# A change to a kernel

A Trainium2 kernel in Tile for eight cores. Each change is traced through the code before it is run; then its result is given, and at the end why.

## The inputs

From the reference program:

~~~python
kernel_name = 'mk_sandwich_d1_jaxref_r8_6a41fa'
~~~

The reference program's inputs, by name, type and shape, before any split over the cores:

~~~text
L0_attn_x: bfloat16 [16, 256, 128]
L0_attn_w_q: bfloat16 [128, 128]
L0_attn_b_q: bfloat16 [128]
L0_attn_w_k: bfloat16 [128, 128]
L0_attn_b_k: bfloat16 [128]
L0_attn_w_v: bfloat16 [128, 128]
L0_attn_b_v: bfloat16 [128]
L0_attn_w_o: bfloat16 [128, 128]
L0_attn_b_o: bfloat16 [128]
L0_ffn_gate_w: bfloat16 [32, 128]
L0_ffn_e_bias: bfloat16 [32]
L0_ffn_up_w: bfloat16 [32, 64, 128]
L0_ffn_down_w: bfloat16 [32, 128, 64]
L0_ffn_shared_up_w: bfloat16 [256, 128]
L0_ffn_shared_down_w: bfloat16 [128, 256]
~~~

## The kernel

This version passes the check below.

~~~python
from concourse import mybir
from concourse.masks import make_identity
AF = mybir.ActivationFunctionType
ALU = mybir.AluOpType
BF = mybir.dt.bfloat16
F32 = mybir.dt.float32
RS8 = 1.0 / (8.0 ** 0.5)
def input_shard_spec():
    return {"L0_attn_x": (("core_a", "core_b", "hbm"), None, None)}
def kernel(tc, ins, outs):
    nc = tc.nc
    out = outs[0]
    with (
        tc.sbuf_pool(name="const", bufs=1) as cp,
        tc.sbuf_pool(name="work", bufs=2) as wp,
        tc.sbuf_pool(name="pts", bufs=4) as pp4,
        tc.psum_pool(name="ps_s", bufs=2) as ps_s,
        tc.psum_pool(name="ps_m", bufs=2) as ps_m,
        tc.psum_pool(name="ps_t", bufs=1) as ps_t,
        tc.psum_pool(name="ps_a", bufs=1) as ps_a,
    ):
        ident = cp.tile([128, 128], BF, name="ident")
        make_identity(nc, ident[:])
        eps = cp.tile([128, 1], F32, name="eps")
        nc.vector.memset(eps[:], 1e-5)
        nc.scalar.preload_act_table_set("natural_log_exp_and_others")
        x = cp.tile([128, 2, 2, 128], BF, name="x")
        nc.sync.dma_start(out=x[:], in_=ins["L0_attn_x"].rearrange("b (p tt) d -> p b tt d", tt=2))
        w4 = cp.tile([128, 4, 128], BF, name="w4")
        nc.scalar.dma_start(out=w4[:, 0, :], in_=ins["L0_attn_w_q"][:, :])
        nc.sync.dma_start(out=w4[:, 1, :], in_=ins["L0_attn_w_k"][:, :])
        brow = cp.tile([1, 2, 128], BF, name="brow")
        bias_pad = cp.tile([1, 2, 128], BF, name="bias_pad")
        nc.scalar.dma_start(out=brow[:, 0, :], in_=ins["L0_attn_b_q"][:].unsqueeze(0))
        nc.sync.dma_start(out=brow[:, 1, :], in_=ins["L0_attn_b_k"][:].unsqueeze(0))
        nc.sync.dma_start(out=w4[:, 2, :], in_=ins["L0_attn_w_v"][:, :])
        nc.gpsimd.dma_start(out=bias_pad[:, 0, :], in_=ins["L0_attn_b_v"][:].unsqueeze(0))
        nc.gpsimd.dma_start(out=bias_pad[:, 1, :], in_=ins["L0_attn_b_o"][:].unsqueeze(0))
        nc.gpsimd.dma_start(out=w4[:, 3, :], in_=ins["L0_attn_w_o"][:, :])
        gate_n = cp.tile([32, 128], BF, name="gate_n")
        nc.gpsimd.dma_start(out=gate_n[:], in_=ins["L0_ffn_gate_w"][:, :])
        ebias = cp.tile([128, 32], BF, name="ebias")
        nc.gpsimd.dma_start(out=ebias[:], in_=ins["L0_ffn_e_bias"][:].partition_broadcast(128))
        sup_n = cp.tile([128, 2, 128], BF, name="sup_n")
        nc.gpsimd.dma_start(out=sup_n[:], in_=ins["L0_ffn_shared_up_w"].rearrange("(c p) d -> p c d", p=128))
        sdn_n = cp.tile([128, 256], BF, name="sdn_n")
        nc.gpsimd.dma_start(out=sdn_n[:], in_=ins["L0_ffn_shared_down_w"][:, :])
        up_n = cp.tile([128, 16, 128], BF, name="up_n")
        dn_n = cp.tile([128, 32, 64], BF, name="dn_n")
        upv = ins["L0_ffn_up_w"].rearrange("(c two) i d -> (two i) c d", two=2)
        dnv = ins["L0_ffn_down_w"].rearrange("e h i -> h e i")
        for k in range(2):
            nc.sync.dma_start(out=up_n[:, 8 * k:8 * k + 8, :], in_=upv[:, 8 * k:8 * k + 8, :])
        for k in range(2):
            nc.sync.dma_start(out=dn_n[:, 16 * k:16 * k + 16, :], in_=dnv[:, 16 * k:16 * k + 16, :])
        onesrow = cp.tile([1, 128], BF, name="onesrow")
        nc.vector.memset(onesrow[:], 1.0)
        mhalf = cp.tile([128, 4], F32, name="mhalf")
        nc.vector.memset(mhalf[:], -0.5)
        WqA = cp.tile([128, 4, 32], BF, name="WqA")
        WqB = cp.tile([128, 4, 32], BF, name="WqB")
        WkA = cp.tile([128, 3, 4, 32], BF, name="WkA")
        WkB = cp.tile([128, 4, 32], BF, name="WkB")
        WvT = cp.tile([128, 128], BF, name="WvT")
        WoT = cp.tile([128, 128], BF, name="WoT")
        for t in (WqA, WqB, WkA, WkB):
            nc.vector.memset(t[:], 0.0)
        brp = cp.tile([1, 6, 4, 32], BF, name="brp")
        nc.vector.memset(brp[:], 0.0)
        for j in range(3):
            nc.vector.memset(brp[:, 2 + j, :, 24 + j:25 + j], 1.0)
        nc.vector.memset(brp[:, 5, :, 8:9], 1.0)
        Va = cp.tile([128, 4, 16, 9], BF, name="Va")
        nc.vector.memset(Va[:, :, :, 8:9], 1.0)
        def rstd_act(mv_var, n, tag):
            l = wp.tile([128, n], F32, name=f"ln_{tag}")
            nc.scalar.activation(out=l[:], in_=mv_var, func=AF.Ln, bias=eps[:], scale=1.0)
            r = wp.tile([128, n], F32, name=f"rs_{tag}")
            nc.scalar.activation(out=r[:], in_=l[:], func=AF.Exp, scale=-0.5)
            return r
        def rstd_pool(mv_var, n, tag):
            ve = wp.tile([128, n], F32, name=f"ve_{tag}")
            nc.vector.tensor_scalar_add(ve[:], mv_var, 1e-5)
            r = wp.tile([128, n], F32, name=f"rs_{tag}")
            nc.gpsimd.tensor_tensor(out=r[:], in0=ve[:], in1=mhalf[:, 0:n], op=ALU.pow)
            return r
        def stats(src_list, tag):
            n = len(src_list)
            mv = wp.tile([128, n, 2], F32, name=f"mv_{tag}")
            for i, s in enumerate(src_list):
                st = wp.tile([128, 6], F32, name=f"st_{tag}")
                nc.vector.bn_stats(out=st[:], in_=s)
                nc.vector.bn_aggr(out=mv[:, i, :], in_=st[:])
            return mv
        def tr_tile():
            return ps_t.tile([128, 8, 128], BF, name="tr")
        xn = cp.tile([128, 4, 128], BF, name="xn")
        xnT = [cp.tile([128, 256], BF, name=f"xnT{b}") for b in range(2)]
        def ln1(b):
            mv = stats([x[:, b, i, :] for i in range(2)], f"l1{b}")
            rstd = rstd_act(mv[:, :, 1], 2, f"l1{b}")
            for i in range(2):
                nc.vector.tensor_scalar(out=xn[:, 2 * b + i, :], in0=x[:, b, i, :], scalar1=mv[:, i, 0:1],
                                        scalar2=rstd[:, i:i + 1], op0=ALU.subtract, op1=ALU.mult)
        def ln1_t(b):
            xt = tr_tile()
            for i in range(2):
                nc.tensor.transpose(xt[:, i, :], xn[:, 2 * b + i, :], ident[:])
            nc.vector.tensor_copy(out=xnT[b][:], in_=xt[:, 0:2, :].rearrange("d i p -> d (i p)"))
        ln1(0)
        nc.vector.tensor_copy(out=brp[:, 0, :, 0:24], in_=brow[:, 0, 0:96].rearrange("o (g y) -> o g y", g=4))
        nc.vector.tensor_copy(out=brp[:, 1, :, 0:8], in_=brow[:, 0, 96:128].rearrange("o (g y) -> o g y", g=4))
        for j in range(3):
            nc.vector.tensor_copy(
                out=brp[:, 2 + j, :, 8 * j:8 * j + 8],
                in_=brow[:, 1, 0:96].rearrange("o (g j y) -> o g j y", g=4, j=3)[:, :, j, :])
        nc.vector.tensor_copy(out=brp[:, 5, :, 0:8], in_=brow[:, 1, 96:128].rearrange("o (g y) -> o g y", g=4))
        wt = ps_m.tile([128, 8, 128], BF, name="mm")
        for i in range(2):
            nc.tensor.transpose(wt[:, i, :], w4[:, i, :], ident[:])
        nc.scalar.activation(out=WqA[:, :, 0:24], in_=wt[:, 0, 0:96].rearrange("d (g y) -> d g y", g=4), func=AF.Copy)
        nc.scalar.activation(out=WqB[:, :, 0:8], in_=wt[:, 0, 96:128].rearrange("d (g y) -> d g y", g=4), func=AF.Copy)
        for j in range(3):
            nc.vector.tensor_copy(
                out=WkA[:, j, :, 8 * j:8 * j + 8],
                in_=wt[:, 1, 0:96].rearrange("d (g j y) -> d g j y", g=4, j=3)[:, :, j, :])
        nc.vector.tensor_copy(out=WkB[:, :, 0:8], in_=wt[:, 1, 96:128].rearrange("d (g y) -> d g y", g=4))
        bc_ps = ps_t.tile([128, 32], F32, name="tr")
        for i in range(6):
            nc.tensor.matmul(out=bc_ps[:, i:i + 1], lhsT=brp[:, i, :, :].rearrange("o g y -> o (g y)"),
                             rhs=onesrow[:, 0:1], start=True, stop=True)
        bcol = cp.tile([128, 6], F32, name="bcol")
        nc.vector.tensor_copy(out=bcol[:], in_=bc_ps[:, 0:6])
        ln1_t(0)
        QK = [[cp.tile([128, 256], BF, name=f"QK{i}_{b}") for i in range(6)] for b in range(2)]
        Wl = (WqA[:], WqB[:], WkA[:, 0], WkA[:, 1], WkA[:, 2], WkB[:])
        def proj(b, engines):
            for n, (i, e) in enumerate(zip((0, 2, 3, 4, 1, 5), engines)):
                pp = (ps_m if n % 2 else ps_t).tile([128, 256], F32, name="mm" if n % 2 else "tr")
                nc.tensor.matmul(out=pp[:], lhsT=Wl[i].rearrange("d g y -> d (g y)"), rhs=xnT[b][:], start=True, stop=True)
                if e == "v":
                    nc.vector.tensor_scalar_add(QK[b][i][:], pp[:], bcol[:, i:i + 1])
                else:
                    nc.scalar.activation(out=QK[b][i][:], in_=pp[:], func=AF.Identity, bias=bcol[:, i:i + 1], scale=1.0)
        def vproj(b):
            vp = ps_m.tile([128, 2, 128], F32, name="mm")
            for i in range(2):
                nc.tensor.matmul(out=vp[:, i, :], lhsT=onesrow[:], rhs=bias_pad[:, 0, :], start=True, stop=False)
                nc.tensor.matmul(out=vp[:, i, :], lhsT=xnT[b][:, 128 * i:128 * i + 128], rhs=WvT[:], start=False, stop=True)
            nc.vector.tensor_copy(out=Va[:, 2 * b:2 * b + 2, :, 0:8], in_=vp[:].rearrange("p i (h y) -> p i h y", h=16))
        def hidx(r, slot):
            return 3 * r + slot if slot < 3 else 12 + r
        o_tiles = {}
        def scores(u):
            b = u // 2
            Qs = (QK[b][0], QK[b][0], QK[b][0], QK[b][1])
            Ks = (QK[b][2], QK[b][3], QK[b][4], QK[b][5])
            pts = []
            for hf in range(2):
                for rp in range(2):
                    sp = ps_s.tile([128, 2, 2, 2, 128], F32, name="sc")
                    for st in range(2):
                        for si in range(2):
                            for ri in range(2):
                                r, slot = 2 * rp + ri, 2 * hf + si
                                nc.tensor.matmul(out=sp[:, ri, si, st, :], lhsT=Ks[slot][32 * r:32 * r + 32, 128 * st:128 * st + 128],
                                                 rhs=Qs[slot][32 * r:32 * r + 32, 128 * (u % 2):128 * (u % 2) + 128], start=True, stop=True)
                    pt = pp4.tile([128, 2, 2, 2, 128], BF, name="pt")
                    nc.scalar.activation(out=pt[:], in_=sp[:], func=AF.Exp, scale=RS8)
                    pts.append((hf, rp, pt))
            return pts
        def av(u, pts):
            b = u // 2
            o_ps = ps_a.tile([128, 16, 9], F32, name="o")
            for hf, rp, pt in pts:
                for ri in range(2):
                    for si in range(2):
                        h = hidx(2 * rp + ri, 2 * hf + si)
                        for st in range(2):
                            nc.tensor.matmul(out=o_ps[:, h, :], lhsT=pt[:, ri, si, st, :], rhs=Va[:, 2 * b + st, h, :],
                                             start=(st == 0), stop=(st == 1))
            return o_ps
        mine = cp.tile([128, 4, 128], BF, name="mine")
        def post(u, o_ps):
            rstd_f = rstd_act if u == 3 else rstd_pool
            rec = wp.tile([128, 16], F32, name="rec")
            nc.vector.reciprocal(rec[:], o_ps[:, :, 8])
            ob = wp.tile([128, 16, 8], BF, name="ob")
            nc.vector.tensor_tensor(out=ob[:], in0=o_ps[:, :, 0:8], in1=rec[:].unsqueeze(2).to_broadcast([128, 16, 8]), op=ALU.mult)
            ot = ps_t.tile([128, 128], BF, name="tr")
            nc.tensor.transpose(ot[:], ob[:].rearrange("p h y -> p (h y)"), ident[:])
            oT = wp.tile([128, 128], BF, name="oT")
            nc.vector.tensor_copy(out=oT[:], in_=ot[:])
            y = ps_t.tile([128, 128], F32, name="tr")
            nc.tensor.matmul(out=y[:], lhsT=onesrow[:], rhs=bias_pad[:, 1, :], start=True, stop=False)
            nc.tensor.matmul(out=y[:], lhsT=oT[:], rhs=WoT[:], start=False, stop=True)
            mv = stats([y[:]], "l2")
            rstd = rstd_f(mv[:, :, 1], 1, "l2")
            w = wp.tile([128, 128], F32, name="w")
            nc.vector.scalar_tensor_tensor(out=w[:], in0=y[:], scalar=rstd[:], in1=x[:, u // 2, u % 2, :], op0=ALU.mult, op1=ALU.add)
            sh = wp.tile([128, 1], F32, name="sh")
            nc.gpsimd.tensor_tensor(out=sh[:], in0=mv[:, :, 0], in1=rstd[:], op=ALU.mult)
            return w, sh
        def ffn(u, w, sh):
            rstd_f = rstd_act if u == 3 else rstd_pool
            mv = stats([w[:]], "l3")
            rstd = rstd_f(mv[:, :, 1], 1, "l3")
            hb = wp.tile([128, 128], BF, name="hb")
            nc.vector.tensor_scalar(out=hb[:], in0=w[:], scalar1=mv[:, 0, 0:1], scalar2=rstd[:], op0=ALU.subtract, op1=ALU.mult)
            ht = ps_t.tile([128, 128], BF, name="tr")
            nc.tensor.transpose(ht[:], hb[:], ident[:])
            hT = wp.tile([128, 128], BF, name="hT")
            nc.vector.tensor_copy(out=hT[:], in_=ht[:])
            lg = ps_t.tile([128, 32], F32, name="tr")
            nc.tensor.matmul(out=lg[:], lhsT=hT[:], rhs=gateT[:], start=True, stop=True)
            ab = wp.tile([128, 32], F32, name="ab")
            nc.scalar.activation(out=ab[:], in_=lg[:], func=AF.Abs)
            ea = wp.tile([128, 32], F32, name="ea")
            nc.scalar.activation(out=ea[:], in_=ab[:], func=AF.Exp, scale=-1.0)
            l0 = wp.tile([128, 32], F32, name="l0")
            nc.scalar.activation(out=l0[:], in_=ea[:], func=AF.Ln, bias=1.0, scale=1.0)
            nl = wp.tile([128, 32], F32, name="nl")
            nc.vector.scalar_tensor_tensor(out=nl[:], in0=lg[:], scalar=0.0, in1=l0[:], op0=ALU.min, op1=ALU.subtract)
            ss = wp.tile([128, 32], F32, name="ss")
            nc.scalar.activation(out=ss[:], in_=nl[:], func=AF.Exp, scale=0.5)
            sg = wp.tile([128, 32], F32, name="sg")
            nc.vector.tensor_tensor(out=sg[:], in0=ss[:], in1=ss[:], op=ALU.mult)
            sc = wp.tile([128, 8, 4], F32, name="scb")
            nc.vector.tensor_tensor(out=sc[:].rearrange("p g k -> p (g k)"), in0=sg[:], in1=ebias[:], op=ALU.add)
            mx = wp.tile([128, 8, 2], F32, name="mx")
            nc.vector.tensor_tensor(out=mx[:], in0=sc[:, :, 0:2], in1=sc[:, :, 2:4], op=ALU.max)
            g3 = wp.tile([128, 8, 3], F32, name="g3")
            nc.vector.tensor_tensor(out=g3[:, :, 1:3], in0=sc[:, :, 0:2], in1=sc[:, :, 2:4], op=ALU.add)
            nc.vector.tensor_tensor(out=g3[:, :, 0], in0=mx[:, :, 0], in1=mx[:, :, 1], op=ALU.add)
            gs = wp.tile([128, 8], F32, name="gs")
            nc.vector.tensor_reduce(out=gs[:], in_=g3[:], axis=mybir.AxisListType.X, op=ALU.max)
            g8 = wp.tile([128, 8], F32, name="g8")
            nc.vector.max(out=g8[:], in_=gs[:])
            mk = wp.tile([128, 32], F32, name="mk")
            nc.vector.scalar_tensor_tensor(out=mk[:].rearrange("p (g k) -> p g k", g=8),
                                           in0=gs[:].unsqueeze(2).to_broadcast([128, 8, 4]), scalar=g8[:, 3:4],
                                           in1=sc[:], op0=ALU.is_ge, op1=ALU.mult)
            t8 = wp.tile([128, 8], F32, name="t8")
            nc.vector.max(out=t8[:], in_=mk[:])
            sC = wp.tile([128, 32], F32, name="sC")
            nc.vector.scalar_tensor_tensor(out=sC[:], in0=mk[:], scalar=t8[:, 5:6], in1=ss[:], op0=ALU.is_ge, op1=ALU.mult)
            shp = ps_m.tile([128, 2, 128], F32, name="mm")
            for c in range(2):
                nc.tensor.matmul(out=shp[:, c, :], lhsT=supT[:, c, :], rhs=hT[:], start=True, stop=True)
            shr = wp.tile([128, 2, 128], BF, name="shr")
            nc.scalar.activation(out=shr[:], in_=shp[:], func=AF.Relu)
            shH = wp.tile([128, 2, 128], BF, name="shH")
            nc.gpsimd.tensor_tensor(out=shH[:], in0=shr[:], in1=shr[:], op=ALU.mult)
            g = wp.tile([128, 4, 512], BF, name="g")
            HT = wp.tile([128, 16, 128], BF, name="HT")
            for k in range(4):
                hp = ps_m.tile([128, 8, 64], F32, name="mm")
                nc.tensor.matmul(out=hp[:].rearrange("p e i -> p (e i)"), lhsT=hT[:],
                                 rhs=upT[:, 4 * k:4 * k + 4, :].rearrange("d c i -> d (c i)"), start=True, stop=True)
                nc.vector.scalar_tensor_tensor(out=g[:, k, :].rearrange("p (e i) -> p e i", e=8), in0=hp[:], scalar=0.0,
                                               in1=sC[:, 8 * k:8 * k + 8].unsqueeze(2).to_broadcast([128, 8, 64]),
                                               op0=ALU.max, op1=ALU.mult)
            wsel = wp.tile([128, 32], F32, name="wsel")
            ws = wp.tile([128, 1], F32, name="ws")
            nc.vector.scalar_tensor_tensor(out=wsel[:], in0=sC[:], scalar=1.0, in1=sC[:], op0=ALU.mult, op1=ALU.mult, accum_out=ws[:])
            wse = wp.tile([128, 1], F32, name="wse")
            nc.vector.tensor_scalar(out=wse[:], in0=ws[:], scalar1=1e-20, scalar2=0.4, op0=ALU.add, op1=ALU.mult)
            rw = wp.tile([128, 1], F32, name="rw")
            nc.vector.reciprocal(rw[:], wse[:])
            for k in range(2):
                t = tr_tile() if k == 0 else ps_m.tile([128, 8, 128], BF, name="mm")
                for c in range(8):
                    cc = 8 * k + c
                    nc.tensor.transpose(t[:, c, :], g[:, cc // 4, 128 * (cc % 4):128 * (cc % 4) + 128], ident[:])
                nc.scalar.activation(out=HT[:, 8 * k:8 * k + 8, :], in_=t[:], func=AF.Square)
            fs = ps_m.tile([128, 128], F32, name="mm")
            for c in range(2):
                nc.tensor.matmul(out=fs[:], lhsT=shH[:, c, :], rhs=sdnT[:, c, :], start=(c == 0), stop=(c == 1))
            fsb = wp.tile([128, 128], F32, name="fsb")
            nc.scalar.activation(out=fsb[:], in_=fs[:], func=AF.Copy)
            f = ps_m.tile([128, 128], F32, name="mm")
            for c in range(16):
                nc.tensor.matmul(out=f[:], lhsT=HT[:, c, :], rhs=dnT[:, c, :], start=(c == 0), stop=(c == 15))
            ft = wp.tile([128, 128], F32, name="ft")
            nc.vector.scalar_tensor_tensor(out=ft[:], in0=f[:], scalar=rw[:], in1=fsb[:], op0=ALU.mult, op1=ALU.add)
            x1 = wp.tile([128, 128], F32, name="x1")
            nc.vector.tensor_scalar(out=x1[:], in0=w[:], scalar1=sh[:], scalar2=None, op0=ALU.subtract)
            mv = stats([ft[:]], "l4")
            rstd = rstd_f(mv[:, :, 1], 1, "l4")
            z = wp.tile([128, 128], F32, name="z4")
            nc.vector.tensor_scalar(out=z[:], in0=ft[:], scalar1=mv[:, 0, 0:1], scalar2=rstd[:], op0=ALU.subtract, op1=ALU.mult)
            nc.vector.tensor_tensor(out=mine[:, u, :], in0=z[:], in1=x1[:], op=ALU.add)
        proj(0, "vavava")
        p0 = scores(0)
        wt2 = tr_tile()
        nc.tensor.transpose(wt2[:, 0, :], w4[:, 2, :], ident[:])
        nc.vector.tensor_copy(out=WvT[:], in_=wt2[:, 0, :])
        vproj(0)
        o0 = av(0, p0)
        ln1(1)
        ln1_t(1)
        proj(1, "vvvvvv")
        vproj(1)
        wt2 = tr_tile()
        nc.tensor.transpose(wt2[:, 0, :], w4[:, 3, :], ident[:])
        nc.vector.tensor_copy(out=WoT[:], in_=wt2[:, 0, :])
        upT = cp.tile([128, 16, 128], BF, name="upT")
        dnT = cp.tile([128, 16, 128], BF, name="dnT")
        supT = cp.tile([128, 2, 128], BF, name="supT")
        sdnT = cp.tile([128, 2, 128], BF, name="sdnT")
        gateT = cp.tile([128, 32], BF, name="gateT")
        t = tr_tile()
        for c in range(2):
            nc.tensor.transpose(t[:, c, :], sup_n[:, c, :], ident[:])
            nc.tensor.transpose(t[:, 2 + c, :], sdn_n[:, 128 * c:128 * c + 128], ident[:])
        nc.tensor.transpose(t[:, 4, 0:32], gate_n[:], ident[0:32, 0:32])
        nc.vector.tensor_copy(out=gateT[:], in_=t[:, 4, 0:32])
        nc.vector.tensor_copy(out=supT[:], in_=t[:, 0:2, :])
        nc.vector.tensor_copy(out=sdnT[:], in_=t[:, 2:4, :])
        for src, dst in ((up_n[:], upT), (dn_n[:].rearrange("h (c two) i -> h c (two i)", two=2), dnT)):
            for k in range(2):
                t = tr_tile()
                for c in range(8):
                    nc.tensor.transpose(t[:, c, :], src[:, 8 * k + c, :], ident[:])
                nc.vector.tensor_copy(out=dst[:, 8 * k:8 * k + 8, :], in_=t[:])
        w = post(0, o0)
        for u in range(4):
            ffn(u, *w)
            if u < 3:
                w = post(u + 1, av(u + 1, scores(u + 1)))
        every = cp.tile([128, 8, 512], BF, name="every")
        with tc.collective(replica_groups=[list(range(8))], shared_outs=[every[:]], sems=1) as cc:
            (recv,) = cc.sems
            inc = cc.remote_dma_broadcast_einops(every[:], mine[:].rearrange("p u d -> p (u d)"), remote_sem=recv, repeat="R p f -> S p R f")
            cc.wait_inc(recv, inc, acquire=[every[:]])
        for b in range(2):
            (nc.sync if b else nc.scalar).dma_start(out=out.rearrange("(r b) (p tt) d -> b p r (tt d)", b=2, tt=2)[b],
                              in_=every[:, :, 256 * b:256 * b + 256])
~~~

## The check

Each version is built for the chip and then run in the instruction-level simulator with its race detector on. The run must end, and the outputs must be finite and agree with the reference within bounds. A version can fail by a data race, a semaphore race, a deadlock, NaN or inf, wrong values, a read of memory that it has not written, or a refusal by the build. The simulator fills memory that was never written with NaN and refuses most reads of bytes that still belong to an earlier tile. Tile gives a tile its slot at its first write; tiles of one tag take their slots in the order in which the code first writes them, while other ready work may be reordered; a deadlock over slots is found when the kernel is built.

## Change 1, to the kernel above

~~~diff
--- before.py
+++ after.py
@@ -1,3 +1,4 @@
+import heapq
 from concourse import mybir
 from concourse.masks import make_identity
 AF = mybir.ActivationFunctionType
@@ -15,8 +16,7 @@
         tc.sbuf_pool(name="work", bufs=2) as wp,
         tc.sbuf_pool(name="pts", bufs=4) as pp4,
         tc.psum_pool(name="ps_s", bufs=2) as ps_s,
-        tc.psum_pool(name="ps_m", bufs=2) as ps_m,
-        tc.psum_pool(name="ps_t", bufs=1) as ps_t,
+        tc.psum_pool(name="ps_m", bufs=3) as ps_m,
         tc.psum_pool(name="ps_a", bufs=1) as ps_a,
     ):
         ident = cp.tile([128, 128], BF, name="ident")
@@ -80,7 +80,7 @@
             return r
         def rstd_pool(mv_var, n, tag):
             ve = wp.tile([128, n], F32, name=f"ve_{tag}")
-            nc.vector.tensor_scalar_add(ve[:], mv_var, 1e-5)
+            nc.gpsimd.tensor_scalar_add(ve[:], mv_var, 1e-5)
             r = wp.tile([128, n], F32, name=f"rs_{tag}")
             nc.gpsimd.tensor_tensor(out=r[:], in0=ve[:], in1=mhalf[:, 0:n], op=ALU.pow)
             return r
@@ -93,7 +93,7 @@
                 nc.vector.bn_aggr(out=mv[:, i, :], in_=st[:])
             return mv
         def tr_tile():
-            return ps_t.tile([128, 8, 128], BF, name="tr")
+            return ps_m.tile([128, 8, 128], BF, name="mm")
         xn = cp.tile([128, 4, 128], BF, name="xn")
         xnT = [cp.tile([128, 256], BF, name=f"xnT{b}") for b in range(2)]
         def ln1(b):
@@ -125,7 +125,7 @@
                 out=WkA[:, j, :, 8 * j:8 * j + 8],
                 in_=wt[:, 1, 0:96].rearrange("d (g j y) -> d g j y", g=4, j=3)[:, :, j, :])
         nc.vector.tensor_copy(out=WkB[:, :, 0:8], in_=wt[:, 1, 96:128].rearrange("d (g y) -> d g y", g=4))
-        bc_ps = ps_t.tile([128, 32], F32, name="tr")
+        bc_ps = ps_m.tile([128, 32], F32, name="mm")
         for i in range(6):
             nc.tensor.matmul(out=bc_ps[:, i:i + 1], lhsT=brp[:, i, :, :].rearrange("o g y -> o (g y)"),
                              rhs=onesrow[:, 0:1], start=True, stop=True)
@@ -136,12 +136,13 @@
         Wl = (WqA[:], WqB[:], WkA[:, 0], WkA[:, 1], WkA[:, 2], WkB[:])
         def proj(b, engines):
             for n, (i, e) in enumerate(zip((0, 2, 3, 4, 1, 5), engines)):
-                pp = (ps_m if n % 2 else ps_t).tile([128, 256], F32, name="mm" if n % 2 else "tr")
+                pp = ps_m.tile([128, 256], F32, name="mm")
                 nc.tensor.matmul(out=pp[:], lhsT=Wl[i].rearrange("d g y -> d (g y)"), rhs=xnT[b][:], start=True, stop=True)
                 if e == "v":
                     nc.vector.tensor_scalar_add(QK[b][i][:], pp[:], bcol[:, i:i + 1])
                 else:
                     nc.scalar.activation(out=QK[b][i][:], in_=pp[:], func=AF.Identity, bias=bcol[:, i:i + 1], scale=1.0)
+                yield
         def vproj(b):
             vp = ps_m.tile([128, 2, 128], F32, name="mm")
             for i in range(2):
@@ -150,12 +151,21 @@
             nc.vector.tensor_copy(out=Va[:, 2 * b:2 * b + 2, :, 0:8], in_=vp[:].rearrange("p i (h y) -> p i h y", h=16))
         def hidx(r, slot):
             return 3 * r + slot if slot < 3 else 12 + r
-        o_tiles = {}
-        def scores(u):
+        out_o = {}
+        def attention(u):
             b = u // 2
             Qs = (QK[b][0], QK[b][0], QK[b][0], QK[b][1])
             Ks = (QK[b][2], QK[b][3], QK[b][4], QK[b][5])
-            pts = []
+            o_ps = ps_a.tile([128, 16, 9], F32, name="o")
+            out_o[u] = o_ps
+            pend = None
+            def av(hf, rp, pt):
+                for ri in range(2):
+                    for si in range(2):
+                        h = hidx(2 * rp + ri, 2 * hf + si)
+                        for st in range(2):
+                            nc.tensor.matmul(out=o_ps[:, h, :], lhsT=pt[:, ri, si, st, :], rhs=Va[:, 2 * b + st, h, :],
+                                             start=(st == 0), stop=(st == 1))
             for hf in range(2):
                 for rp in range(2):
                     sp = ps_s.tile([128, 2, 2, 2, 128], F32, name="sc")
@@ -167,90 +177,115 @@
                                                  rhs=Qs[slot][32 * r:32 * r + 32, 128 * (u % 2):128 * (u % 2) + 128], start=True, stop=True)
                     pt = pp4.tile([128, 2, 2, 2, 128], BF, name="pt")
                     nc.scalar.activation(out=pt[:], in_=sp[:], func=AF.Exp, scale=RS8)
-                    pts.append((hf, rp, pt))
-            return pts
-        def av(u, pts):
-            b = u // 2
-            o_ps = ps_a.tile([128, 16, 9], F32, name="o")
-            for hf, rp, pt in pts:
-                for ri in range(2):
-                    for si in range(2):
-                        h = hidx(2 * rp + ri, 2 * hf + si)
-                        for st in range(2):
-                            nc.tensor.matmul(out=o_ps[:, h, :], lhsT=pt[:, ri, si, st, :], rhs=Va[:, 2 * b + st, h, :],
-                                             start=(st == 0), stop=(st == 1))
-            return o_ps
+                    if pend:
+                        av(*pend)
+                    pend = (hf, rp, pt)
+                    yield 1.0
+            yield 0.9
+            av(*pend)
         mine = cp.tile([128, 4, 128], BF, name="mine")
-        def post(u, o_ps):
-            rstd_f = rstd_act if u == 3 else rstd_pool
+        def chain(u):
+            o_ps = out_o[u]
+            rstd_f = rstd_act if u >= 2 else rstd_pool
             rec = wp.tile([128, 16], F32, name="rec")
             nc.vector.reciprocal(rec[:], o_ps[:, :, 8])
+            yield 0.2
             ob = wp.tile([128, 16, 8], BF, name="ob")
             nc.vector.tensor_tensor(out=ob[:], in0=o_ps[:, :, 0:8], in1=rec[:].unsqueeze(2).to_broadcast([128, 16, 8]), op=ALU.mult)
-            ot = ps_t.tile([128, 128], BF, name="tr")
+            yield 0.2
+            ot = ps_m.tile([128, 128], BF, name="mm")
             nc.tensor.transpose(ot[:], ob[:].rearrange("p h y -> p (h y)"), ident[:])
+            yield 0.2
             oT = wp.tile([128, 128], BF, name="oT")
             nc.vector.tensor_copy(out=oT[:], in_=ot[:])
-            y = ps_t.tile([128, 128], F32, name="tr")
+            yield 0.2
+            y = ps_m.tile([128, 128], F32, name="mm")
             nc.tensor.matmul(out=y[:], lhsT=onesrow[:], rhs=bias_pad[:, 1, :], start=True, stop=False)
+            yield 0.2
             nc.tensor.matmul(out=y[:], lhsT=oT[:], rhs=WoT[:], start=False, stop=True)
+            yield 0.2
             mv = stats([y[:]], "l2")
+            yield 0.2
             rstd = rstd_f(mv[:, :, 1], 1, "l2")
+            yield 0.2
             w = wp.tile([128, 128], F32, name="w")
             nc.vector.scalar_tensor_tensor(out=w[:], in0=y[:], scalar=rstd[:], in1=x[:, u // 2, u % 2, :], op0=ALU.mult, op1=ALU.add)
+            yield 0.2
             sh = wp.tile([128, 1], F32, name="sh")
             nc.gpsimd.tensor_tensor(out=sh[:], in0=mv[:, :, 0], in1=rstd[:], op=ALU.mult)
-            return w, sh
-        def ffn(u, w, sh):
-            rstd_f = rstd_act if u == 3 else rstd_pool
+            yield 0.2
             mv = stats([w[:]], "l3")
+            yield 0.2
             rstd = rstd_f(mv[:, :, 1], 1, "l3")
+            yield 0.2
             hb = wp.tile([128, 128], BF, name="hb")
             nc.vector.tensor_scalar(out=hb[:], in0=w[:], scalar1=mv[:, 0, 0:1], scalar2=rstd[:], op0=ALU.subtract, op1=ALU.mult)
-            ht = ps_t.tile([128, 128], BF, name="tr")
+            yield 0.2
+            ht = ps_m.tile([128, 128], BF, name="mm")
             nc.tensor.transpose(ht[:], hb[:], ident[:])
+            yield 0.2
             hT = wp.tile([128, 128], BF, name="hT")
             nc.vector.tensor_copy(out=hT[:], in_=ht[:])
-            lg = ps_t.tile([128, 32], F32, name="tr")
+            yield 0.2
+            lg = ps_m.tile([128, 32], F32, name="mm")
             nc.tensor.matmul(out=lg[:], lhsT=hT[:], rhs=gateT[:], start=True, stop=True)
+            yield 0.2
             ab = wp.tile([128, 32], F32, name="ab")
             nc.scalar.activation(out=ab[:], in_=lg[:], func=AF.Abs)
+            yield 0.2
             ea = wp.tile([128, 32], F32, name="ea")
             nc.scalar.activation(out=ea[:], in_=ab[:], func=AF.Exp, scale=-1.0)
+            yield 0.2
             l0 = wp.tile([128, 32], F32, name="l0")
             nc.scalar.activation(out=l0[:], in_=ea[:], func=AF.Ln, bias=1.0, scale=1.0)
+            yield 0.2
             nl = wp.tile([128, 32], F32, name="nl")
             nc.vector.scalar_tensor_tensor(out=nl[:], in0=lg[:], scalar=0.0, in1=l0[:], op0=ALU.min, op1=ALU.subtract)
+            yield 0.2
             ss = wp.tile([128, 32], F32, name="ss")
             nc.scalar.activation(out=ss[:], in_=nl[:], func=AF.Exp, scale=0.5)
+            yield 0.2
             sg = wp.tile([128, 32], F32, name="sg")
             nc.vector.tensor_tensor(out=sg[:], in0=ss[:], in1=ss[:], op=ALU.mult)
+            yield 0.2
             sc = wp.tile([128, 8, 4], F32, name="scb")
             nc.vector.tensor_tensor(out=sc[:].rearrange("p g k -> p (g k)"), in0=sg[:], in1=ebias[:], op=ALU.add)
+            yield 0.2
             mx = wp.tile([128, 8, 2], F32, name="mx")
             nc.vector.tensor_tensor(out=mx[:], in0=sc[:, :, 0:2], in1=sc[:, :, 2:4], op=ALU.max)
+            yield 0.2
             g3 = wp.tile([128, 8, 3], F32, name="g3")
             nc.vector.tensor_tensor(out=g3[:, :, 1:3], in0=sc[:, :, 0:2], in1=sc[:, :, 2:4], op=ALU.add)
+            yield 0.2
             nc.vector.tensor_tensor(out=g3[:, :, 0], in0=mx[:, :, 0], in1=mx[:, :, 1], op=ALU.add)
+            yield 0.2
             gs = wp.tile([128, 8], F32, name="gs")
             nc.vector.tensor_reduce(out=gs[:], in_=g3[:], axis=mybir.AxisListType.X, op=ALU.max)
+            yield 0.2
             g8 = wp.tile([128, 8], F32, name="g8")
             nc.vector.max(out=g8[:], in_=gs[:])
+            yield 0.2
             mk = wp.tile([128, 32], F32, name="mk")
             nc.vector.scalar_tensor_tensor(out=mk[:].rearrange("p (g k) -> p g k", g=8),
                                            in0=gs[:].unsqueeze(2).to_broadcast([128, 8, 4]), scalar=g8[:, 3:4],
                                            in1=sc[:], op0=ALU.is_ge, op1=ALU.mult)
+            yield 0.2
             t8 = wp.tile([128, 8], F32, name="t8")
             nc.vector.max(out=t8[:], in_=mk[:])
+            yield 0.2
             sC = wp.tile([128, 32], F32, name="sC")
             nc.vector.scalar_tensor_tensor(out=sC[:], in0=mk[:], scalar=t8[:, 5:6], in1=ss[:], op0=ALU.is_ge, op1=ALU.mult)
+            yield 0.2
             shp = ps_m.tile([128, 2, 128], F32, name="mm")
             for c in range(2):
                 nc.tensor.matmul(out=shp[:, c, :], lhsT=supT[:, c, :], rhs=hT[:], start=True, stop=True)
+            yield 0.2
             shr = wp.tile([128, 2, 128], BF, name="shr")
             nc.scalar.activation(out=shr[:], in_=shp[:], func=AF.Relu)
+            yield 0.2
             shH = wp.tile([128, 2, 128], BF, name="shH")
             nc.gpsimd.tensor_tensor(out=shH[:], in0=shr[:], in1=shr[:], op=ALU.mult)
+            yield 0.2
             g = wp.tile([128, 4, 512], BF, name="g")
             HT = wp.tile([128, 16, 128], BF, name="HT")
             for k in range(4):
@@ -260,74 +295,105 @@
                 nc.vector.scalar_tensor_tensor(out=g[:, k, :].rearrange("p (e i) -> p e i", e=8), in0=hp[:], scalar=0.0,
                                                in1=sC[:, 8 * k:8 * k + 8].unsqueeze(2).to_broadcast([128, 8, 64]),
                                                op0=ALU.max, op1=ALU.mult)
+                yield 0.5
+            yield 0.2
             wsel = wp.tile([128, 32], F32, name="wsel")
             ws = wp.tile([128, 1], F32, name="ws")
             nc.vector.scalar_tensor_tensor(out=wsel[:], in0=sC[:], scalar=1.0, in1=sC[:], op0=ALU.mult, op1=ALU.mult, accum_out=ws[:])
+            yield 0.2
             wse = wp.tile([128, 1], F32, name="wse")
             nc.vector.tensor_scalar(out=wse[:], in0=ws[:], scalar1=1e-20, scalar2=0.4, op0=ALU.add, op1=ALU.mult)
+            yield 0.2
             rw = wp.tile([128, 1], F32, name="rw")
             nc.vector.reciprocal(rw[:], wse[:])
+            yield 0.2
             for k in range(2):
-                t = tr_tile() if k == 0 else ps_m.tile([128, 8, 128], BF, name="mm")
+                t = tr_tile()
                 for c in range(8):
                     cc = 8 * k + c
                     nc.tensor.transpose(t[:, c, :], g[:, cc // 4, 128 * (cc % 4):128 * (cc % 4) + 128], ident[:])
                 nc.scalar.activation(out=HT[:, 8 * k:8 * k + 8, :], in_=t[:], func=AF.Square)
+                yield 0.5
+            yield 0.2
             fs = ps_m.tile([128, 128], F32, name="mm")
             for c in range(2):
                 nc.tensor.matmul(out=fs[:], lhsT=shH[:, c, :], rhs=sdnT[:, c, :], start=(c == 0), stop=(c == 1))
+            yield 0.2
             fsb = wp.tile([128, 128], F32, name="fsb")
             nc.scalar.activation(out=fsb[:], in_=fs[:], func=AF.Copy)
+            yield 0.2
             f = ps_m.tile([128, 128], F32, name="mm")
             for c in range(16):
                 nc.tensor.matmul(out=f[:], lhsT=HT[:, c, :], rhs=dnT[:, c, :], start=(c == 0), stop=(c == 15))
+            yield 0.2
             ft = wp.tile([128, 128], F32, name="ft")
             nc.vector.scalar_tensor_tensor(out=ft[:], in0=f[:], scalar=rw[:], in1=fsb[:], op0=ALU.mult, op1=ALU.add)
+            yield 0.2
             x1 = wp.tile([128, 128], F32, name="x1")
             nc.vector.tensor_scalar(out=x1[:], in0=w[:], scalar1=sh[:], scalar2=None, op0=ALU.subtract)
+            yield 0.2
             mv = stats([ft[:]], "l4")
+            yield 0.2
             rstd = rstd_f(mv[:, :, 1], 1, "l4")
+            yield 0.2
             z = wp.tile([128, 128], F32, name="z4")
             nc.vector.tensor_scalar(out=z[:], in0=ft[:], scalar1=mv[:, 0, 0:1], scalar2=rstd[:], op0=ALU.subtract, op1=ALU.mult)
+            yield 0.2
             nc.vector.tensor_tensor(out=mine[:, u, :], in0=z[:], in1=x1[:], op=ALU.add)
-        proj(0, "vavava")
-        p0 = scores(0)
-        wt2 = tr_tile()
-        nc.tensor.transpose(wt2[:, 0, :], w4[:, 2, :], ident[:])
-        nc.vector.tensor_copy(out=WvT[:], in_=wt2[:, 0, :])
-        vproj(0)
-        o0 = av(0, p0)
-        ln1(1)
-        ln1_t(1)
-        proj(1, "vvvvvv")
-        vproj(1)
-        wt2 = tr_tile()
-        nc.tensor.transpose(wt2[:, 0, :], w4[:, 3, :], ident[:])
-        nc.vector.tensor_copy(out=WoT[:], in_=wt2[:, 0, :])
         upT = cp.tile([128, 16, 128], BF, name="upT")
         dnT = cp.tile([128, 16, 128], BF, name="dnT")
         supT = cp.tile([128, 2, 128], BF, name="supT")
         sdnT = cp.tile([128, 2, 128], BF, name="sdnT")
         gateT = cp.tile([128, 32], BF, name="gateT")
-        t = tr_tile()
-        for c in range(2):
-            nc.tensor.transpose(t[:, c, :], sup_n[:, c, :], ident[:])
-            nc.tensor.transpose(t[:, 2 + c, :], sdn_n[:, 128 * c:128 * c + 128], ident[:])
-        nc.tensor.transpose(t[:, 4, 0:32], gate_n[:], ident[0:32, 0:32])
-        nc.vector.tensor_copy(out=gateT[:], in_=t[:, 4, 0:32])
-        nc.vector.tensor_copy(out=supT[:], in_=t[:, 0:2, :])
-        nc.vector.tensor_copy(out=sdnT[:], in_=t[:, 2:4, :])
-        for src, dst in ((up_n[:], upT), (dn_n[:].rearrange("h (c two) i -> h c (two i)", two=2), dnT)):
-            for k in range(2):
-                t = tr_tile()
-                for c in range(8):
-                    nc.tensor.transpose(t[:, c, :], src[:, 8 * k + c, :], ident[:])
-                nc.vector.tensor_copy(out=dst[:, 8 * k:8 * k + 8, :], in_=t[:])
-        w = post(0, o0)
-        for u in range(4):
-            ffn(u, *w)
-            if u < 3:
-                w = post(u + 1, av(u + 1, scores(u + 1)))
+        def weights_a():
+            wt2 = tr_tile()
+            nc.tensor.transpose(wt2[:, 0, :], w4[:, 2, :], ident[:])
+            nc.vector.tensor_copy(out=WvT[:], in_=wt2[:, 0, :])
+            yield 0.3
+            vproj(0)
+            yield 0.6
+            ln1(1)
+            yield 0.6
+            ln1_t(1)
+            yield 0.6
+            for _ in proj(1, "vvvvvv"):
+                yield 0.4
+            vproj(1)
+            yield 0.4
+        def weights_b():
+            wt2 = tr_tile()
+            nc.tensor.transpose(wt2[:, 0, :], w4[:, 3, :], ident[:])
+            nc.vector.tensor_copy(out=WoT[:], in_=wt2[:, 0, :])
+            yield 0.3
+            t = tr_tile()
+            for c in range(2):
+                nc.tensor.transpose(t[:, c, :], sup_n[:, c, :], ident[:])
+                nc.tensor.transpose(t[:, 2 + c, :], sdn_n[:, 128 * c:128 * c + 128], ident[:])
+            nc.tensor.transpose(t[:, 4, 0:32], gate_n[:], ident[0:32, 0:32])
+            nc.vector.tensor_copy(out=gateT[:], in_=t[:, 4, 0:32])
+            nc.vector.tensor_copy(out=supT[:], in_=t[:, 0:2, :])
+            nc.vector.tensor_copy(out=sdnT[:], in_=t[:, 2:4, :])
+            yield 1.0
+            for src, dst in ((up_n[:], upT), (dn_n[:].rearrange("h (c two) i -> h c (two i)", two=2), dnT)):
+                for k in range(2):
+                    t = tr_tile()
+                    for c in range(8):
+                        nc.tensor.transpose(t[:, c, :], src[:, 8 * k + c, :], ident[:])
+                    nc.vector.tensor_copy(out=dst[:, 8 * k:8 * k + 8, :], in_=t[:])
+                    yield 1.5
+        def units(u):
+            yield from attention(u)
+            yield 0.5
+            yield from chain(u)
+        for _ in proj(0, "vavava"):
+            pass
+        heap = [(1.0, 0, weights_a()), (6.0, 1, weights_b())] + [(4.0 * u, 2 + u, units(u)) for u in range(4)]
+        heapq.heapify(heap)
+        while heap:
+            t_, n_, g_ = heapq.heappop(heap)
+            dt = next(g_, None)
+            if dt is not None:
+                heapq.heappush(heap, (t_ + dt, n_, g_))
         every = cp.tile([128, 8, 512], BF, name="every")
         with tc.collective(replica_groups=[list(range(8))], shared_outs=[every[:]], sems=1) as cc:
             (recv,) = cc.sems
~~~

### Trace

1. Hunks in order:
   - `import heapq` is added.
   - `ps_t` is removed and `ps_m` grows to bufs=3. Every "tr" tile becomes "mm".
   - `rstd_pool` does its add on `nc.gpsimd`.
   - `tr_tile`, `bc_ps` and `pp` now draw from `ps_m`, and `proj` becomes a generator.
   - `scores` and `av` merge into the generator `attention`, with `pend` delaying each AV group by one step. `o_ps` is created at the start.
   - `post` and `ffn` merge into the generator `chain`, with a yield after nearly every line. `rstd_act` now serves u >= 2.
   - The weight preparation becomes `weights_a` and `weights_b`.
   - A heap keyed on time interleaves two weight generators and four units.

2. PSUM space. An `sc` tile is 2·2·2·128·4 = 4096 bytes, two banks, and bufs=2 gives 4 banks. "mm" takes 3: the largest is 2048 bytes, such as `hp` at 8·64·4 or `tr_tile` at 8·128·2. "o" is 16·9·4 = 576 bytes, one bank. The sum is 8 of 8, so it fits.

3. The moved add. `nc.gpsimd.tensor_scalar_add(ve[:], mv_var, 1e-5)` reads `mv` and writes `ve`, both from `wp`, which is SBUF. The Trainium skill's PSUM page bars GpSimd only from PSUM, and no PSUM operand appears. The following `pow` reads `ve` on the same engine across the same partitions, and Tile supplies the semaphores. Legal.

4. Times of the units. Unit u starts at T = 4u. `attention` is entered at T, T+1, T+2 and T+3 for the four score groups, at T+4 for the bare 0.9 yield, and at T+4.9 for the last `av(*pend)`. `chain` starts at C = T+5.4, so C = 5.4, 9.4, 13.4, 17.4.

5. Is a "w" slot demanded before it can be freed? Within a chain, `w` is written at C+1.6 and `x1`, its last reader, is traced at C+11.6. For u=2, `w` is traced at 15.0, while `x1` of u=0 is traced at 17.0. With bufs=2, `w`(2) must therefore pass behind `x1`(0). That instruction reads only `w`(0) and `sh`(0) and takes the first "x1" slot, so it needs no later "mm" tile. Ready work may be moved ahead, so no cycle arises. The same holds for `sh`, and for u=3 behind `x1`(1), which takes the second "x1" slot.

6. Is the single "o" slot a cycle? The first write of `o`(u+1) is traced at T+5.0, and the readers `rec` and `ob` of `o`(u) at T+5.4 and T+5.6. The write must wait for `ob`(u). `ob`(u) needs `o`(u) and an "ob" slot freed by `ot`(u-2), traced earlier. Nothing in that chain waits on `o`(u+1), so the suspicion closes.

7. "hT": the last reader of `hT`(0) is `hp` k=3 at C+8.3 = 13.7. `hT`(2) is written at 13.4+2.8 = 16.2. The code order already frees the slot.

8. The weights of `weights_b` against chain 0. `WoT` is traced at 6.0 and read by `y` at 5.4+1.0 = 6.4. `gateT`, `supT` and `sdnT` come at 6.3; `lg` reads at 8.4 and `shp` at 11.6. `upT` comes at 7.3 and 8.8 and is read from 12.2. `dnT` comes at 10.3 and 11.8; `f` reads at 16.6. Every write precedes its read in the trace.

9. The same test for `weights_a` and batch 1. It enters at 1.0 (`WvT`), 1.3 (`vproj(0)`), 1.9 (`ln1(1)`), 2.5 (`ln1_t(1)`), then `proj(1)` at 3.1, 3.5, 3.9, 4.3, 4.7, 5.1, and `vproj(1)` at 5.5. Unit 2 starts at 8.0, so its QK and Va are ready.

10. Now unit 0 against `vproj(0)`. The heap begins with (0.0, 2), (1.0, 0), (4.0, 3), (6.0, 1), (8.0, 4), (12.0, 5).
    - Pop (0.0, 2): group (0,0), `pt`, `pend` is None so no AV; `pend = (0, 0, pt)`; pushed at (1.0, 2).
    - Pop (1.0, 0), which wins the tie by its smaller second field: `WvT` is transposed and copied, `yield 0.3`, pushed at (1.3, 0).
    - Pop (1.0, 2): group (0,1), then `if pend: av(*pend)`. This traces `rhs=Va[:, 2 * b + st, h, :]` with b=0, st=0 and 1.
    - Pop (1.3, 0): `vproj(0)` with `nc.vector.tensor_copy(out=Va[:, 2 * b:2 * b + 2, :, 0:8], ...)`.

11. Who wrote `Va[:, 0:2, h, 0:8]` before the AV? The only earlier write is `nc.vector.memset(Va[:, :, :, 8:9], 1.0)`, which covers column 8 alone. Columns 0 to 7 have no writer under any name, and `Va` sits in the bufs=1 constant pool. For (hf, rp) = (0, 0), the heads are `hidx(0,0)=0`, `hidx(0,1)=1`, 3 and 4. Their 8 value columns are all unwritten.

12. Could scheduling repair this? Tile takes dependencies from the order in which the code is traced. The later `tensor_copy` becomes a write after the read, so it is held behind these matmuls. The read-first order is fixed on every schedule, and it is ordered, so it is no race. In the former code `vproj(0)` stood before `o0 = av(0, p0)`; the interleave loses that order for the first group only. The second group's AV is traced at 2.0, after 1.3.

13. Weighing. Space, slots and the GpSimd operand give no fault. The certain one is the first AV group of unit 0 reading `Va` columns 0 to 7 before any write, met early in the run. The memory there is the simulator's NaN fill. The forecast is a read of memory never written.

Verdict before the run: it reads memory that it has not written, or goes out of bounds (chance of passing: 3 in 100).

### Result

The version read memory that it had not written, or went out of bounds.

~~~text
concourse.bass_interp.WorkerFailure: Worker process crashed during simulation: 1 (exit code 1), 2 (exit code 1), 3 (exit code 1), 4 (exit code 1), 5 (exit code 1), 6 (exit code 1), 7 (exit code 1), 8 (exit code 1)
Worker 1 raised RuntimeError: Attempt to read data for sbuf tensor Va_167 (id: 27) accessed memory that's partially uninitialized
(The other workers' errors are in this exception's `raised`, and on stderr.)
~~~

## Trying a fix

Steps 10 and 11 found this: the message names `Va`, partially uninitialized where the first AV group reads columns 0 to 7. `vproj(0)` must be traced before unit 0's entry at 1.0; starting `weights_a()` at 0.5 supplies that and keeps the interleave.

~~~diff
--- before.py
+++ after.py
@@ -388,5 +388,5 @@
         for _ in proj(0, "vavava"):
             pass
-        heap = [(1.0, 0, weights_a()), (6.0, 1, weights_b())] + [(4.0 * u, 2 + u, units(u)) for u in range(4)]
+        heap = [(0.5, 0, weights_a()), (6.0, 1, weights_b())] + [(4.0 * u, 2 + u, units(u)) for u in range(4)]
         heapq.heapify(heap)
         while heap:
~~~

`WvT` is now traced at 0.5 and `vproj(0)` at 0.8, before the first AV at 1.0. Batch 1 is prepared by 5.0, before unit 2 at 8.0. PSUM stays at 8 banks. Only early "mm" writes change order, each with prompt readers. The failing version passed the build, so a new slot deadlock is unlikely; a hidden later fault is the remaining risk. Chance of passing: 90 in 100.

The patched version passed the check.

The run confirms that `vproj(0)`, traced at 0.8 and so before 1.0, cures the fault; the patched version was not run on a chip. It gives up only the later place of `weights_a()`. Calling `vproj(0)` before the heap would also do, with the `WvT` lines. "Only early "mm" writes change order" is false: no two "mm" writes change order between themselves, since even before the patch the last one of `weights_a`, `vproj(1)` at 5.5, preceded `ot` at 5.8. What changes is the place of the work of `weights_a` among the steps of `attention` and `chain`: `vproj(0)` now stands before the first AV group.

## Why change 1 failed

For these AV matmuls, memory must be written before it is read: the rule is the checker's, and the message shows it for `Va`. One column of nine was written and eight were not, which fits "partially". Before the change, `vproj(0)` stood before `o0 = av(0, p0)`, and that straight-line order protected the read.

The result on a chip would be harmed too (not run): the matmul would take whatever those bytes held into heads 0, 1, 3 and 4 of unit 0.

The trace in hindsight. The forecast was right. Steps 10 and 11 decided it, by popping the heap through the tie at 1.0 and by finding that column 8 alone had been written. The message does not name the reading matmul, which those steps supply. The patched version leaves the units' start times alone, so its pass supports the closures of steps 5 and 6 about the "w", "sh" and "o" slots at build time; step 5 rested on Tile moving ready work ahead. It also carries the Pool add of step 3.

To carry over. When straight-line code becomes generators interleaved by a time heap, pop the heap by hand through the first ties and check, for each read of a tile, that a write of every part it reads was traced earlier; a write of one column does not serve the others.
